# A change to a kernel

A Trainium2 kernel in Tile for eight cores. Each change is traced through the code before it is run; then its result is given, and at the end why.

## The inputs

From the reference program:

~~~python
kernel_name = 'mk_metaformer_d1_conv_nhwc256_f90abe'
~~~

The reference program's inputs, by name, type and shape, before any split over the cores:

~~~text
x: bfloat16 [4, 64, 64, 256]
L0_conv_kernel: bfloat16 [3, 3, 256, 256]
L0_conv_bias: bfloat16 [256]
L0_conv_offset_kernel: bfloat16 [3, 3, 256, 27]
L0_conv_offset_bias: bfloat16 [27]
L0_ffn_router_w: bfloat16 [8, 256]
L0_ffn_w1: bfloat16 [8, 256, 256]
L0_ffn_b1: bfloat16 [8, 256]
L0_ffn_w2: bfloat16 [8, 256, 256]
L0_ffn_b2: bfloat16 [8, 256]
~~~

## The kernel

This version passes the check below.

~~~python
import numpy as np
import concourse.bass as bass
from concourse import mybir
from concourse.libnrt import PhysicalAddress, get_dma_mask_from_physical, logical_to_physical_core_id
from concourse.masks import make_identity
F32 = mybir.dt.float32
BF16 = mybir.dt.bfloat16
FP16 = mybir.dt.float16
I32 = mybir.dt.int32
I16 = mybir.dt.int16
ALU = mybir.AluOpType
ACT = mybir.ActivationFunctionType
AX = mybir.AxisListType
NG = 16
NE = 8
Y_LIM = 4.5
X_LIM = 5.5
def input_shard_spec():
    return {"x": (("core_a", "core_b"), None, None, None)}
def _tables():
    p = np.arange(128)
    c4, r = (p % 64) % 4, p // 64
    k = np.arange(9)
    base = np.zeros((128, 2, 9), np.float32)
    base[:, 0, :] = (r - 0.5)[:, None] + (k // 3 - 1)[None, :]
    base[:, 1, :] = (c4 - 1.5)[:, None] + (k % 3 - 1)[None, :]
    wc = np.zeros((128, 2), np.float32)
    wc[:, 0] = (p % 40) // 4 - 4.5
    wc[:, 1] = 4 * (p // 40) + p % 4 - 5.5
    msk = np.ones((2, 128, 20), np.float32)
    msk[0, :, 0:2] = 0.0
    msk[1, :, 18:20] = 0.0
    org = np.zeros((2, 128, 2, 16), np.float32)
    for hh in range(2):
        org[hh, :, 0, :] = 32 * hh + 2 * np.arange(16)[None, :]
        org[hh, :, 1, :] = (4 * ((p % 64) // 4))[:, None]
    return base, wc, msk, org
def kernel(tc, ins, outs):
    nc = tc.nc
    V, S, T, G, SP = nc.vector, nc.scalar, nc.tensor, nc.gpsimd, nc.sync
    x, out = ins["x"], outs[0]
    pid = nc.partition_id()
    h = pid % 2
    base_np, wc_np, msk_np, org_np = _tables()
    base_d = nc.inline_tensor(base_np, name="t_base")
    wc_d = nc.inline_tensor(wc_np, name="t_wc")
    msk_d = nc.inline_tensor(msk_np, name="t_msk")
    org_d = nc.inline_tensor(org_np, name="t_org")
    from contextlib import ExitStack
    with ExitStack() as st:
        cp = st.enter_context(tc.tile_pool(name="const", bufs=1))
        sp = st.enter_context(tc.tile_pool(name="small", bufs=2))
        dp = st.enter_context(tc.tile_pool(name="dram", bufs=1, space=bass.MemoryType.DRAM))
        pp = st.enter_context(tc.tile_pool(name="psum", bufs=1, space=bass.MemoryType.PSUM))
        wp = st.enter_context(tc.tile_pool(name="work", bufs=2))
        xpad = dp.tile([18, 40, 4, 256], BF16, name="xpad")
        co = dp.tile([NG, 3, 128, 9], FP16, name="co")
        cbd = dp.tile([4, NE * 512], BF16, name="cbd")
        xfull = dp.tile([4096, 256], BF16, name="xfull")
        X = cp.tile([128, 20, 256], BF16, name="X")
        xf = x[0]
        def rows(r0, n):
            return xf[bass.ds(r0, n), :, :].rearrange("(i r) c d -> (r c) i d", r=2)
        SP.dma_start(out=X[:, 0:2, :], in_=rows(28 * h, 4))
        SP.dma_start(out=X[:, 2:6, :], in_=rows(32 * h, 8))
        SP.dma_start(out=X[:, 6:10, :], in_=rows(32 * h + 8, 8))
        SP.dma_start(out=X[:, 10:14, :], in_=rows(32 * h + 16, 8))
        SP.dma_start(out=X[:, 14:18, :], in_=rows(32 * h + 24, 8))
        SP.dma_start(out=X[:, 18:20, :], in_=rows(28 * h + 32, 4))
        msk = cp.tile([128, 20], F32, name="msk")
        S.dma_start(out=msk[:], in_=msk_d[bass.ds(h, 1), :, :].rearrange("o p i -> (o p) i"))
        Wof = cp.tile([128, 18, 27], BF16, name="Wof")
        S.dma_start(out=Wof[:], in_=ins["L0_conv_offset_kernel"].rearrange("a b (h p) f -> p (a b h) f", p=128))
        ob = cp.tile([1, 27], BF16, name="ob")
        S.dma_start(out=ob[:], in_=ins["L0_conv_offset_bias"].rearrange("(o f) -> o f", o=1))
        base = cp.tile([128, 2, 9], F32, name="base")
        S.dma_start(out=base[:], in_=base_d[:, :, :])
        wcs = cp.tile([128, 2], F32, name="wcs")
        S.dma_start(out=wcs[:], in_=wc_d[:, :])
        cb_ = cp.tile([128, 256], BF16, name="cb_")
        S.dma_start(out=cb_[:], in_=ins["L0_conv_bias"].rearrange("(o f) -> o f", o=1).broadcast_to([128, 256]))
        b1r = cp.tile([16, 128], BF16, name="b1r")
        S.dma_start(out=b1r[:], in_=ins["L0_ffn_b1"].rearrange("e (h p) -> (e h) p", p=128))
        b2 = cp.tile([8, 256], BF16, name="b2")
        S.dma_start(out=b2[:], in_=ins["L0_ffn_b2"][:, :])
        rwr = cp.tile([8, 256], BF16, name="rwr")
        S.dma_start(out=rwr[:], in_=ins["L0_ffn_router_w"][:, :])
        ident = cp.tile([128, 128], BF16, name="ident")
        make_identity(nc, ident[:])
        ones = cp.tile([1, 128], BF16, name="ones")
        V.memset(ones[:], 1.0)
        onec = cp.tile([128, 1], BF16, name="onec")
        V.memset(onec[:], 1.0)
        zer = cp.tile([40, 4 * 256], BF16, name="zer")
        V.memset(zer[:], 0.0)
        G.dma_start(out=xpad[0].rearrange("r c d -> r (c d)"), in_=zer[:])
        G.dma_start(out=xpad[17].rearrange("r c d -> r (c d)"), in_=zer[:])
        nwc = cp.tile([128, 2], F32, name="nwc")
        Wc = cp.tile([128, 18, 256], BF16, name="Wc")
        w1 = cp.tile([128, NE, 2, 256], BF16, name="w1")
        w2 = cp.tile([128, NE, 2, 256], BF16, name="w2")
        b1 = cp.tile([128, 16], F32, name="b1")
        rw = cp.tile([128, 2, 8], BF16, name="rw")
        mhalf = cp.tile([128, 8], F32, name="mhalf")
        V.memset(mhalf[:], -0.5)
        def rsqrt_pool(var, n, eps, y):
            ve = sp.tile([128, n], F32, name=f"ve{n}")
            G.tensor_scalar(ve[:], var, eps, None, ALU.add)
            G.tensor_tensor(y, ve[:], mhalf[:, 0:n], ALU.pow)
        def rsqrt(var, n, eps, y):
            ve = sp.tile([128, n], F32, name=f"rs_ve{n}")
            V.tensor_scalar(ve[:], var, eps, None, ALU.add)
            ii = sp.tile([128, n], I32, name=f"rs_i{n}")
            V.tensor_scalar(ii[:], ve[:].bitcast(I32), 1, None, ALU.logical_shift_right)
            V.tensor_scalar(y.bitcast(I32), ii[:], -1.0, float(0x5F3759DF), ALU.mult, ALU.add)
            t = sp.tile([128, n], F32, name=f"rs_t{n}")
            for _ in range(3):
                V.tensor_tensor(t[:], y, y, ALU.mult)
                V.scalar_tensor_tensor(t[:], t[:], -0.5, ve[:], ALU.mult, ALU.mult)
                V.scalar_tensor_tensor(y, t[:], 1.5, y, ALU.add, ALU.mult)
        def layer_norm_tiles(src, dst, n, eps, mask):
            mv = sp.tile([128, n, 2], F32, name=f"mv{n}")
            for i in range(n):
                bs = sp.tile([128, 6], F32, name="bs")
                V.bn_stats(bs[:], src[:, i, :])
                V.bn_aggr(mv[:, i, :], bs[:])
            rstd = sp.tile([128, n], F32, name=f"rstd{n}")
            rsqrt(mv[:, :, 1], n, eps, rstd[:])
            if mask is not None:
                V.tensor_tensor(rstd[:], rstd[:], mask, ALU.mult)
            for i in range(n):
                V.tensor_scalar(dst[:, i, :], src[:, i, :], mv[:, i, 0:1], rstd[:, i:i + 1], ALU.subtract, ALU.mult)
        p1 = tc.tile_pool(name="p1", bufs=1)
        p1s = p1.__enter__()
        xnT = p1s.tile([128, 3, 2, 36, 64], BF16, name="xnT")
        G.memset(xnT[:, 0, :, :, 0:1], 0.0)
        G.memset(xnT[:, 2, :, :, 63:64], 0.0)
        cot = cp.tile([128, NG, 3, 9], FP16, name="cot")
        far = cp.tile([128, 4, 2], F32, name="far")
        xns, pos = {}, {}
        TS = [(0, 5), (5, 10), (10, 15), (15, 20)]
        GS = [(0, 2), (2, 7), (7, 12), (12, 16)]
        mvs, rss, nms = {}, {}, {}
        def a_st(ch):
            t0, t1 = TS[ch]
            n = t1 - t0
            mv = mvs[ch] = sp.tile([128, n, 2], F32, name="mvA")
            bs = sp.tile([128, n, 6], F32, name="bsA")
            for i in range(n):
                V.bn_stats(bs[:, i, :], X[:, t0 + i, :])
            for i in range(n):
                V.bn_aggr(mv[:, i, :], bs[:, i, :])
            rs = rss[ch] = sp.tile([128, n], F32, name="rsA")
            rsqrt_pool(mv[:, :, 1], n, 1e-6, rs[:])
            G.tensor_tensor(rs[:], rs[:], msk[:, t0:t1], ALU.mult)
        def a_xn(ch):
            t0, t1 = TS[ch]
            n, mv, rs = t1 - t0, mvs[ch], rss[ch]
            xn = xns[ch] = p1s.tile([128, n, 256], BF16, name="xn", tag="xn", bufs=4)
            nv = n if ch == 0 else 3
            if nv < n:
                nm = sp.tile([128, n], F32, name="nmA")
                V.scalar_tensor_tensor(nm[:], mv[:, :, 0], -1.0, rs[:], ALU.mult, ALU.mult)
            for i in range(nv):
                V.tensor_scalar(xn[:, i, :], X[:, t0 + i, :], mv[:, i, 0:1], rs[:, i:i + 1], ALU.subtract, ALU.mult)
            for i in range(nv, n):
                S.activation(xn[:, i, :], X[:, t0 + i, :], ACT.Identity, bias=nm[:, i:i + 1], scale=rs[:, i:i + 1])
        def a_xs(ch):
            for i in range(*TS[ch]):
                SP.dma_start(out=xpad[1:17, 2 * i].rearrange("q c d -> q (c d)"), in_=xns[ch][0:64, i - TS[ch][0], :])
        def a_xw(ch):
            for i in range(*TS[ch]):
                G.dma_start(out=xpad[1:17, 2 * i + 1].rearrange("q c d -> q (c d)"), in_=xns[ch][64:128, i - TS[ch][0], :])
        def a_rows(ch):
            tiles = [i for i in range(*TS[ch]) if 1 <= i <= 18]
            return tiles, 2 * tiles[0] - 2, 2 * tiles[-1]
        def a_tp(ch):
            xn = xns[ch]
            tiles, ro, re = a_rows(ch)
            for hh in range(2):
                pt = pp.tile([128, len(tiles), 128], BF16, name="pt", tag="cv", bufs=2)
                for m, i in enumerate(tiles):
                    T.transpose(pt[:, m, :], xn[:, i - TS[ch][0], 128 * hh:128 * hh + 128], ident[:])
                S.copy(xnT[:, 1, hh, ro:re, :], pt[:].rearrange("p n (r c) -> p (n r) c", r=2))
        def a_sh(ch):
            _, ro, re = a_rows(ch)
            for hh in range(2):
                src = xnT[:, 1, hh, ro:re, :]
                V.tensor_copy(xnT[:, 0, hh, ro:re, 1:64], src[:, :, 0:63])
                V.tensor_copy(xnT[:, 2, hh, ro:re, 0:63], src[:, :, 1:64])
        def a_off(ch):
            g0, g1 = GS[ch]
            po = pos[ch] = pp.tile([128, g1 - g0, 27], F32, name="po", tag="ph2", bufs=2)
            for g in range(g0, g1):
                T.matmul(po[:, g - g0, :], lhsT=ones[:], rhs=ob[:], start=True, stop=False)
                n = 0
                for k in range(9):
                    for hh in range(2):
                        n += 1
                        r0 = 2 * g + k // 3 + 1
                        T.matmul(po[:, g - g0, :], lhsT=xnT[:, k % 3, hh, r0:r0 + 2, :], rhs=Wof[:, 2 * k + hh, :],
                                 start=False, stop=(n == 18))
        def a_co(ch):
            g0, g1 = GS[ch]
            m, po = g1 - g0, pos[ch]
            th = sp.tile([128, m, 9], F32, name=f"th{m}")
            S.activation(th[:], po[:, :, 18:27], ACT.Tanh, scale=0.5)
            V.tensor_tensor(cot[:, g0:g1, 0:2, :], po[:, :, 0:18].rearrange("p g (k a) -> p g a k", a=2),
                            base[:].rearrange("p (o a) k -> p o a k", o=1).broadcast_to([128, m, 2, 9]), ALU.add)
            V.tensor_scalar(cot[:, g0:g1, 2, :], th[:], 0.5, 0.5, ALU.mult, ALU.add)
            SP.dma_start(out=co[g0:g1].rearrange("g a p k -> p (g a) k"), in_=cot[:, g0:g1].rearrange("p g a k -> p (g a) k"))
            ab = sp.tile([128, m, 2, 9], FP16, name=f"ab{m}")
            V.tensor_scalar(ab[:].bitcast(I16), cot[:, g0:g1, 0:2, :].bitcast(I16), 0x7FFF, None, ALU.bitwise_and)
            V.tensor_reduce(far[:, ch, :], ab[:].rearrange("p g a k -> p a g k"), axis=AX.XY, op=ALU.max)
        Ss, wins, cobs = {}, {}, {}
        def fetch(g):
            cob = cobs[g] = wp.tile([128, 3, 1152], FP16, name="cob", bufs=5)
            SP.dma_start(out=cob[0:120].rearrange("p a t -> p (a t)"), in_=bass.AP(co.tensor, co[g].offset, [[0, 120], [1, 3456]]))
            win = wins[g] = wp.tile([120, 16, 256], BF16, name="win", bufs=4)
            for d in range(3):
                SP.dma_start(out=win[40 * d:40 * d + 40],
                             in_=xpad[d:d + 16, 2 * g:2 * g + 10].rearrange("q r c d -> (r c) q d"))
        def weights_y(g, M=G):
            cob = cobs[g][0:120]
            V.tensor_scalar(cob[:, 0], cob[:, 0, :], wcs[0:120, 0:1], None, ALU.subtract)
            V.tensor_scalar(cob[:, 0].bitcast(I16), cob[:, 0].bitcast(I16), 0x7FFF, None, ALU.bitwise_and)
            V.tensor_scalar(cob[:, 0], cob[:, 0], 1.0, 1.0, ALU.min, ALU.subtract)
            M.tensor_tensor(cob[:, 0], cob[:, 0], cob[:, 2], ALU.mult)
        def weights_xa(g):
            cob = cobs[g][0:120]
            S.activation(cob[:, 1], cob[:, 1], ACT.Abs, bias=nwc[0:120, 1:2])
        def weights_xb(g):
            cob = cobs[g][0:120]
            V.tensor_scalar(cob[:, 1], cob[:, 1], 1.0, 1.0, ALU.min, ALU.subtract)
        def weights2(g):
            cob = cobs[g][0:120]
            V.tensor_tensor(cob[:, 1], cob[:, 1], cob[:, 0], ALU.mult)
            Ss[g] = cob[:, 1].rearrange("p (r j c k) -> p r j c k", r=2, j=16, c=4)
        bils = {}
        def hats(g, fill=lambda: None):
            win, Sv = wins[g], Ss[g]
            bil = bils[g] = wp.tile([128, 2, 9, 128], BF16, name="bil", bufs=2)
            j0 = 0
            for nj in (6, 5, 5):
                for hh in range(2):
                    ph = pp.tile([128, 512], F32, name="ph", bufs=4)
                    ov = ph[:, 0:72 * nj].rearrange("p (k r j c) -> p r j c k", k=9, r=2, j=nj)
                    for jj in range(nj):
                        T.matmul(ov[:, :, jj], lhsT=win[:, j0 + jj, 128 * hh:128 * hh + 128],
                                 rhs=Sv[:, :, j0 + jj], start=True, stop=True)
                    bo = bil[:, hh].rearrange("p k (r q) -> p (k r) q", r=2)[:, :, 4 * j0:4 * (j0 + nj)]
                    src = ph[:, 0:72 * nj].rearrange("p (k q) -> p k q", q=4 * nj)
                    if hh == 1 and j0 < 11:
                        V.tensor_copy(bo, src)
                    else:
                        S.copy(bo, src)
                    if hh == 1 and j0 < 11:
                        fill()
                j0 += nj
        def far_samples():
            with tc.tile_pool(name="slow", bufs=1) as fp, tc.tile_pool(name="slow2", bufs=2) as f2:
                org = fp.tile([128, 2, 16], F32, name="org")
                SP.dma_start(out=org[:], in_=org_d[bass.ds(h, 1)].rearrange("o p a g -> (o p) a g"))
                with tc.For_i(0, 16, 1) as it:
                    xi = f2.tile([128, 2, 256], BF16, name="xi")
                    SP.dma_start(out=xi[:], in_=xf[bass.ds(it * 4, 4), :, :].rearrange("(i r) c d -> (r c) i d", r=2))
                    xo = f2.tile([128, 2, 256], BF16, name="xo")
                    layer_norm_tiles(xi, xo, 2, 1e-6, None)
                    SP.dma_start(out=xfull[bass.ds(it * 256, 256), :].rearrange("(i p) d -> p i d", p=128), in_=xo[:])
                shp = [128, 16, 9]
                ft = lambda nm: fp.tile(shp, F32, name=nm)
                W, inw, pos = [[None] * 2, [None] * 2], [[None] * 2, [None] * 2], [[None] * 2, [None] * 2]
                for a, (sh, lo, hi) in enumerate(((0.5, -4.0, 5.0), (1.5, -4.0, 7.0))):
                    u, f0, tmp = ft(f"u{a}"), ft(f"f{a}"), ft(f"tmp{a}")
                    V.tensor_scalar(u[:], cot[:, :, a, :], 100.0, -100.0, ALU.min, ALU.max)
                    V.tensor_scalar(u[:], u[:], sh, None, ALU.add)
                    V.tensor_scalar(f0[:], u[:], -0.5, None, ALU.add)
                    V.tensor_scalar(f0[:], f0[:], 12582912.0, None, ALU.add)
                    V.tensor_scalar(f0[:], f0[:], -12582912.0, None, ALU.add)
                    for c in range(2):
                        if c:
                            V.tensor_scalar(f0[:], f0[:], 1.0, None, ALU.add)
                        w, iw, ps = ft(f"w{a}{c}"), ft(f"iw{a}{c}"), ft(f"ps{a}{c}")
                        V.tensor_tensor(w[:], u[:], f0[:], ALU.subtract)
                        V.tensor_scalar(tmp[:], w[:], -1.0, None, ALU.mult)
                        V.tensor_tensor(w[:], w[:], tmp[:], ALU.max)
                        V.tensor_scalar(w[:], w[:], -1.0, 1.0, ALU.mult, ALU.add)
                        V.tensor_scalar(w[:], w[:], 0.0, None, ALU.max)
                        V.tensor_scalar(iw[:], f0[:], lo, None, ALU.is_ge)
                        V.tensor_scalar(tmp[:], f0[:], hi, None, ALU.is_le)
                        V.tensor_tensor(iw[:], iw[:], tmp[:], ALU.mult)
                        V.tensor_tensor(ps[:], f0[:], org[:, a, :].rearrange("p (g o) -> p g o", o=1).broadcast_to(shp), ALU.add)
                        V.tensor_scalar(tmp[:], ps[:], 0.0, None, ALU.is_ge)
                        V.tensor_tensor(w[:], w[:], tmp[:], ALU.mult)
                        V.tensor_scalar(tmp[:], ps[:], 63.0, None, ALU.is_le)
                        V.tensor_tensor(w[:], w[:], tmp[:], ALU.mult)
                        V.tensor_scalar(ps[:], ps[:], 0.0, 63.0, ALU.max, ALU.min)
                        W[a][c], inw[a][c], pos[a][c] = w, iw, ps
                wt = fp.tile([128, 16, 36], F32, name="wt")
                ix = fp.tile([128, 16, 36], I32, name="ix")
                tq = ft("tq")
                for cy in range(2):
                    for cx in range(2):
                        sl = slice(9 * (2 * cy + cx), 9 * (2 * cy + cx) + 9)
                        V.tensor_tensor(tq[:], inw[0][cy][:], inw[1][cx][:], ALU.mult)
                        V.tensor_scalar(tq[:], tq[:], -1.0, 1.0, ALU.mult, ALU.add)
                        V.tensor_tensor(tq[:], tq[:], W[0][cy][:], ALU.mult)
                        V.tensor_tensor(tq[:], tq[:], W[1][cx][:], ALU.mult)
                        V.tensor_tensor(wt[:, :, sl], tq[:], cot[:, :, 2, :], ALU.mult)
                        V.scalar_tensor_tensor(tq[:], pos[0][cy][:], 64.0, pos[1][cx][:], ALU.mult, ALU.add)
                        V.tensor_copy(ix[:, :, sl], tq[:])
                with tc.For_i(0, 16, 1) as it:
                    wg = f2.tile([128, 36], F32, name="wg")
                    V.tensor_copy(wg[:], wt[:, bass.ds(it, 1), :].rearrange("p o q -> p (o q)"))
                    ig = f2.tile([128, 36], I32, name="ig")
                    V.tensor_copy(ig[:], ix[:, bass.ds(it, 1), :].rearrange("p o q -> p (o q)"))
                    pc = pp.tile([128, 256], F32, name="pcs", tag="ph2", bufs=2)
                    for k in range(9):
                        acc = None
                        for c in range(4):
                            q = 9 * c + k
                            gt = f2.tile([128, 256], BF16, name="gt")
                            G.indirect_dma_start(out=gt[:], out_offset=None, in_=xfull[:, :],
                                                 in_offset=bass.IndirectOffsetOnAxis(ap=ig[:, q:q + 1], axis=0))
                            na = f2.tile([128, 256], F32 if c < 3 else BF16, name="ac" if c < 3 else "acb")
                            if c == 0:
                                V.tensor_scalar(na[:], gt[:], wg[:, q:q + 1], None, ALU.mult)
                            else:
                                V.scalar_tensor_tensor(na[:], gt[:], wg[:, q:q + 1], acc[:], ALU.mult, ALU.add)
                            acc = na
                        ptf = pp.tile([128, 2, 128], BF16, name="ptf", tag="ph", bufs=4)
                        for hh in range(2):
                            T.transpose(ptf[:, hh, :], acc[:, 128 * hh:128 * hh + 128], ident[:])
                        sm = f2.tile([128, 2, 128], BF16, name="sm")
                        V.tensor_copy(sm[:], ptf[:])
                        for hh in range(2):
                            T.matmul(pc[:], lhsT=sm[:, hh, :], rhs=Wc[:, 2 * k + hh, :],
                                     start=(k == 0 and hh == 0), stop=(k == 8 and hh == 1))
                    xg = X[:, bass.ds(it + 2, 1), :].rearrange("p o d -> p (o d)")
                    V.tensor_tensor(xg, xg, pc[:], ALU.add)
        ms = st.enter_context(tc.manual_schedule())
        for k in range(3):
            SP.dma_start(out=Wc[:, 6 * k:6 * k + 6, :], in_=ins["L0_conv_kernel"][k].rearrange("b (h p) f -> p (b h) f", p=128))
        a_st(0)
        a_st(1)
        a_xn(0)
        a_xs(0)
        a_xw(0)
        a_tp(0)
        a_st(2)
        a_xn(1)
        a_xs(1)
        a_xw(1)
        a_tp(1)
        a_sh(0)
        a_off(0)
        a_st(3)
        a_xn(2)
        a_tp(2)
        a_co(0)
        fetch(0)
        fetch(1)
        a_xw(2)
        a_sh(1)
        a_off(1)
        G.tensor_scalar(nwc[:], wcs[:], -1.0, None, ALU.mult)
        a_xn(3)
        a_xw(3)
        a_tp(3)
        a_sh(2)
        a_off(2)
        a_sh(3)
        a_off(3)
        a_co(1)
        fetch(2)
        weights_xa(0)
        weights_y(0, V)
        weights_xb(0)
        weights2(0)
        a_co(2)
        a_co(3)
        fm = sp.tile([128, 2], F32, name="fm")
        V.tensor_reduce(fm[:], far[:].rearrange("p c a -> p a c"), axis=AX.X, op=ALU.max)
        fy = sp.tile([128, 1], F32, name="fy")
        V.tensor_scalar(fy[:], fm[:, 0:1], X_LIM - Y_LIM, None, ALU.add)
        fb = sp.tile([128, 1], BF16, name="fb")
        V.tensor_tensor(fy[:], fy[:], fm[:, 1:2], ALU.max)
        V.tensor_scalar(fb[:], fy[:], X_LIM, None, ALU.is_gt)
        hats(0)
        pf = pp.tile([1, 256], F32, name="pf", tag="cv", bufs=2)
        T.matmul(pf[:, 0:1], lhsT=onec[:], rhs=fb[:], start=True, stop=True)
        fi = sp.tile([1, 1], I32, name="fi")
        V.tensor_copy(fi[:], pf[:, 0:1])
        pt = pp.tile([128, 3, 16], BF16, name="ptb", tag="cv", bufs=2)
        T.transpose(pt[:, 0, 0:16], b1r[:], ident[0:16, 0:16])
        T.transpose(pt[:, 1, 0:8], rwr[:, 0:128], ident[0:8, 0:8])
        T.transpose(pt[:, 2, 0:8], rwr[:, 128:256], ident[0:8, 0:8])
        V.tensor_copy(b1[:], pt[:, 0, :])
        V.tensor_copy(rw[:], pt[:, 1:3, 0:8])
        state, toks = {}, {}
        def conv(g, part):
            if part == 0:
                pcs[g] = pp.tile([128, 256], F32, name="pc", tag="cv", bufs=2)
            for n in (range(10) if part == 0 else range(10, 18)):
                T.matmul(pcs[g][:], lhsT=bils[g][:, n % 2, n // 2, :], rhs=Wc[:, n, :], start=(n == 0), stop=(n == 17))
        pcs = {}
        conv(0, 0)
        conv(0, 1)
        weights_xa(1)
        weights_y(1, V)
        weights_xb(1)
        weights2(1)
        weights_xa(2)
        weights_y(2)
        weights_xb(2)
        fetch(3)
        a_xs(2)
        a_xs(3)
        p1.__exit__(None, None, None)
        flag = nc.values_load(fi[0:1, 0:1], min_val=0, max_val=128)
        with tc.If(flag > 0):
            far_samples()
        mp = st.enter_context(tc.tile_pool(name="moe", bufs=2))
        O = [cp.tile([128, 4, 256], BF16, name=f"O{b}") for b in range(4)]
        EV = dp.tile([NG * 8, 128, 256], BF16, name="EV")
        def begin(b):
            state[b] = dict(
                tokT=mp.tile([128, 2, 512], BF16, name="tokT", bufs=3),
                lg=sp.tile([128, 4, 8], F32, name="lg"),
                basef=mp.tile([128, 4, 256], F32, name="basef", bufs=3))
        xbs = {}
        def residual(g):
            xbs[g] = wp.tile([128, 256], F32, name="xb", bufs=3)
            G.tensor_tensor(xbs[g][:], X[:, g + 2, :], cb_[:], ALU.add)
        def ln2(g):
            pc = pcs[g]
            t = wp.tile([128, 256], F32, name="t", bufs=3)
            V.tensor_tensor(t[:], pc[:], xbs[g][:], ALU.add)
            bs = sp.tile([128, 6], F32, name="bs2")
            mv = sp.tile([128, 2], F32, name="mv2")
            V.bn_stats(bs[:], t[:])
            V.bn_aggr(mv[:], bs[:])
            rstd = sp.tile([128, 1], F32, name="rstdB", bufs=3)
            nm = sp.tile([128, 1], F32, name="nm2", bufs=3)
            nmm = sp.tile([128, 1], F32, name="nmm2")
            G.tensor_scalar(nmm[:], mv[:, 0:1], -1.0, None, ALU.mult)
            rsqrt_pool(mv[:, 1:2], 1, 1e-5, rstd[:])
            G.tensor_tensor(nm[:], nmm[:], rstd[:], ALU.mult)
            lns[g] = t, nm, rstd
        lns = {}
        def ln2b(g):
            t, nm, rstd = lns[g]
            tok = toks[g] = wp.tile([128, 256], BF16, name="tok")
            S.activation(tok[:], t[:], ACT.Identity, bias=nm[:], scale=rstd[:])
            G.tensor_tensor(state[g // 4]["basef"][:, g % 4, :], t[:], tok[:], ALU.add)
        def tr(g):
            s, gb, tok = state[g // 4], g % 4, toks[g]
            pt = pp.tile([128, 2, 128], BF16, name="pt2", tag="cv", bufs=2)
            for hh in range(2):
                T.transpose(pt[:, hh, :], tok[:, 128 * hh:128 * hh + 128], ident[:])
            S.copy(s["tokT"][:, :, 128 * gb:128 * gb + 128], pt[:])
        def logits(g):
            s, gb = state[g // 4], g % 4
            pl = pp.tile([128, 8], F32, name="pl", tag="cv", bufs=2)
            for hh in range(2):
                T.matmul(pl[:], lhsT=s["tokT"][:, hh, 128 * gb:128 * gb + 128], rhs=rw[:, hh, :], start=(hh == 0), stop=(hh == 1))
            V.tensor_copy(s["lg"][:, gb, :], pl[:])
        def router(b):
            s = state[b]
            lg = s["lg"]
            bc = lambda ap: ap.broadcast_to([128, 4, 8])
            m8 = sp.tile([128, 4, 8], F32, name="m8")
            for i in range(4):
                V.max(m8[:, i, :], lg[:, i, :])
            d = sp.tile([128, 4, 8], F32, name="d")
            V.tensor_tensor(d[:], lg[:], bc(m8[:, :, 0:1]), ALU.subtract)
            mk = sp.tile([128, 4, 8], F32, name="mk")
            V.tensor_tensor(mk[:], lg[:], bc(m8[:, :, 1:2]), ALU.is_ge)
            th = sp.tile([128, 4, 8], F32, name="th2")
            S.activation(th[:], d[:], ACT.Tanh, scale=0.5)
            den = sp.tile([128, 4, 8], F32, name="den")
            V.tensor_scalar(den[:], th[:], -1.0, 1.0, ALU.mult, ALU.add)
            V.reciprocal(den[:], den[:])
            V.scalar_tensor_tensor(d[:], th[:], 1.0, den[:], ALU.add, ALU.mult)
            em = sp.tile([128, 4, 8], F32, name="em")
            V.tensor_tensor(em[:], d[:], mk[:], ALU.mult)
            z = sp.tile([128, 4, 1], F32, name="z")
            V.tensor_reduce(z[:, :, 0], d[:], axis=AX.X, op=ALU.add)
            z2 = sp.tile([128, 4, 1], F32, name="z2")
            V.tensor_reduce(z2[:, :, 0], em[:], axis=AX.X, op=ALU.add)
            V.scalar_tensor_tensor(z[:], z[:], 1e-12, z2[:], ALU.mult, ALU.max)
            V.reciprocal(z[:], z[:])
            s["comb"] = sp.tile([128, 4, 8], BF16, name="comb")
            V.tensor_tensor(s["comb"][:], em[:], bc(z[:]), ALU.mult)
        def router2(b):
            s = state[b]
            pt = pp.tile([8, 4, 128], BF16, name="pt3", tag="cv", bufs=2)
            for i in range(4):
                T.transpose(pt[:, i, :], s["comb"][:, i, :], ident[:])
            combT = sp.tile([8, 512], BF16, name="combT")
            V.tensor_copy(combT[:], pt[:].rearrange("p a b -> p (a b)"))
            SP.dma_start(out=cbd[b].rearrange("(e t) -> e t", e=8), in_=combT[:])
            CB = mp.tile([128, NE, 512], BF16, name="CB", bufs=2)
            SP.dma_start(out=CB[:].rearrange("p e t -> p (e t)"), in_=bass.AP(cbd.tensor, cbd[b].offset, [[0, 128], [1, NE * 512]]))
            s["CB"], s["combT"] = CB, combT
        late = []
        def flush():
            while late:
                late.pop(0)()
        def moe(b):
            s = state[b]
            HS = []
            for e in range(NE):
                hs = mp.tile([128, 2, 512], BF16, name=f"HS{e}", bufs=1)
                HS.append(hs)
                for hh in range(2):
                    ph2 = pp.tile([128, 512], F32, name="ph2", bufs=2)
                    for dd in range(2):
                        T.matmul(ph2[:], lhsT=w1[:, e, dd, 128 * hh:128 * hh + 128], rhs=s["tokT"][:, dd, :], start=(dd == 0), stop=(dd == 1))
                    hg = wp.tile([128, 512], BF16, name="hg", bufs=4)
                    S.activation(hg[:], ph2[:], ACT.Gelu, bias=b1[:, 2 * e + hh:2 * e + hh + 1])
                    flush()
                    late.append(lambda hs=hs, hh=hh, hg=hg, e=e: V.tensor_tensor(hs[:, hh, :], hg[:], s["CB"][:, e, :], ALU.mult))
                    yield
            flush()
            for i in range(4):
                py = pp.tile([128, 256], F32, name="py", tag="ph2", bufs=2)
                T.matmul(py[:], lhsT=s["combT"][:, 128 * i:128 * i + 128], rhs=b2[:], start=True, stop=False)
                for e in range(NE):
                    for hh in range(2):
                        T.matmul(py[:], lhsT=HS[e][:, hh, 128 * i:128 * i + 128], rhs=w2[:, e, hh, :], start=False, stop=(e == 7 and hh == 1))
                flush()
                late.append(lambda i=i, py=py: V.tensor_tensor(O[b][:, i, :], py[:], s["basef"][:, i, :], ALU.add))
                yield
            flush()
        of = out.rearrange("a b c d -> (a b c d)").rearrange("(g p d) -> g p d", p=128, d=256)
        r0 = pid == 0
        pieces = [(0, 0, 4), (1, 0, 4), (2, 0, 4), (3, 0, 2), (3, 2, 3), (3, 3, 4)]
        with tc.collective(replica_groups=[list(range(8))], shared_outs=[EV[:]], sems=len(pieces)) as cc:
            def send(n):
                flush()
                b, i0, i1 = pieces[n]
                SP.dma_start(out=of[4 * b + i0:4 * b + i1].rearrange("g p d -> p g d"), in_=O[b][:, i0:i1, :], cond=r0)
                for arm in tc.SwitchCoreId([mybir.EngineType.Pool], n=128):
                    rank = arm.logical % 8
                    if rank == 0:
                        if n == 0:
                            cc.wait_entry_barrier(synchronizes=[EV[:]])
                        cc.wait_inc(cc.sems[n], 3 * 16 + 4 * 8, acquire=[EV[:]])
                        continue
                    dst = logical_to_physical_core_id(arm.logical - rank, arm.node_id_4)
                    pa = PhysicalAddress.from_phys(dst, node_id=arm.node_id_4)
                    g = 16 * rank + 4 * b
                    cc.remote_dma(EV[g + i0:g + i1].rearrange("g p d -> p g d"), O[b][:, i0:i1, :],
                                  remote_sem=cc.sems[n], pid=pa.pnc, routing_id=pa.rid,
                                  dma_engine_mask=get_dma_mask_from_physical(int(arm) % 128, dst))
            def collect(n):
                b, i0, i1 = pieces[n]
                sl = lambda t: t.rearrange("(r g) p d -> r g p d", r=8)[1:8, 4 * b + i0:4 * b + i1].rearrange("r g p d -> r (g p d)")
                SP.dma_start(out=sl(of), in_=sl(EV[:]), cond=r0)
            gens = []
            def fill():
                while gens:
                    try:
                        next(gens[0])
                        return
                    except StopIteration:
                        gens.pop(0)
            sends = {0: 10, 1: 14}
            collects = {0: 12, 1: 16}
            for g in range(NG + 1):
                if g + 4 < NG:
                    fetch(g + 4)
                if g == 1:
                    SP.dma_start(out=w1[:].rearrange("p e h f -> p (e h) f"), in_=ins["L0_ffn_w1"].rearrange("e (h p) f -> p (e h) f", p=128))
                if g == 3:
                    SP.dma_start(out=w2[:].rearrange("p e h f -> p (e h) f"), in_=ins["L0_ffn_w2"].rearrange("e (h p) f -> p (e h) f", p=128))
                if g % 4 == 0 and g < NG:
                    begin(g // 4)
                if 0 < g and g + 2 < NG:
                    weights2(g + 2)
                if g in (6, 10, 14):
                    gens.append(moe((g - 6) // 4))
                if g + 1 < NG:
                    hats(g + 1, fill)
                if g % 4 == 1 and g > 1:
                    router2(g // 4 - 1)
                if 0 < g and g + 3 < NG:
                    weights_y(g + 3)
                if 1 <= g:
                    ln2b(g - 1)
                if 0 < g < NG:
                    conv(g, 0)
                if g >= 1:
                    tr(g - 1)
                if 0 < g < NG:
                    conv(g, 1)
                if g < NG:
                    if g == 0:
                        residual(0)
                    ln2(g)
                    if g + 1 < NG:
                        residual(g + 1)
                if g == 0:
                    weights2(2)
                    weights_y(3)
                if g + 3 < NG:
                    weights_xa(g + 3)
                fill()
                if g >= 1:
                    logits(g - 1)
                if g + 3 < NG:
                    weights_xb(g + 3)
                fill()
                if g >= 1 and g % 4 == 0:
                    router(g // 4 - 1)
                fill()
                for n in sends:
                    if sends[n] == g:
                        send(n)
                for n in collects:
                    if collects[n] == g:
                        collect(n)
                fill()
            for _ in range(3):
                fill()
            router2(3)
            while gens:
                fill()
            gens.append(moe(3))
            fill()
            send(2)
            for _ in range(17):
                fill()
            collect(2)
            send(3)
            fill()
            send(4)
            collect(3)
            fill()
            send(5)
            collect(4)
            collect(5)
~~~

## The check

Each version is built for the chip and then run in the instruction-level simulator with its race detector on. The run must end, and the outputs must be finite and agree with the reference within bounds. A version can fail by a data race, a semaphore race, a deadlock, NaN or inf, wrong values, a read of memory that it has not written, or a refusal by the build. The simulator fills memory that was never written with NaN and refuses most reads of bytes that still belong to an earlier tile. Tile gives a tile its slot at its first write; tiles of one tag take their slots in the order in which the code first writes them, while other ready work may be reordered; a deadlock over slots is found when the kernel is built.

## Change 1, to the kernel above

~~~diff
--- before.py
+++ after.py
@@ -215,17 +215,20 @@
         Ss, wins, cobs = {}, {}, {}
         def fetch(g):
             cob = cobs[g] = wp.tile([128, 3, 1152], FP16, name="cob", bufs=5)
-            SP.dma_start(out=cob[0:120].rearrange("p a t -> p (a t)"), in_=bass.AP(co.tensor, co[g].offset, [[0, 120], [1, 3456]]))
+            SP.dma_start(out=cob[0:1].rearrange("p a t -> p (a t)"), in_=bass.AP(co.tensor, co[g].offset, [[3456, 1], [1, 3456]]))
             win = wins[g] = wp.tile([120, 16, 256], BF16, name="win", bufs=4)
             for d in range(3):
                 SP.dma_start(out=win[40 * d:40 * d + 40],
                              in_=xpad[d:d + 16, 2 * g:2 * g + 10].rearrange("q r c d -> (r c) q d"))
-        def weights_y(g, M=G):
+        def spread(g):
+            c = cobs[g]
+            G.partition_broadcast(c[0:120].rearrange("p a t -> p (a t)"), c[0:1].rearrange("p a t -> p (a t)"), channels=120)
+        def weights_y(g):
             cob = cobs[g][0:120]
             V.tensor_scalar(cob[:, 0], cob[:, 0, :], wcs[0:120, 0:1], None, ALU.subtract)
             V.tensor_scalar(cob[:, 0].bitcast(I16), cob[:, 0].bitcast(I16), 0x7FFF, None, ALU.bitwise_and)
             V.tensor_scalar(cob[:, 0], cob[:, 0], 1.0, 1.0, ALU.min, ALU.subtract)
-            M.tensor_tensor(cob[:, 0], cob[:, 0], cob[:, 2], ALU.mult)
+            V.tensor_tensor(cob[:, 0], cob[:, 0], cob[:, 2], ALU.mult)
         def weights_xa(g):
             cob = cobs[g][0:120]
             S.activation(cob[:, 1], cob[:, 1], ACT.Abs, bias=nwc[0:120, 1:2])
@@ -341,6 +344,8 @@
         ms = st.enter_context(tc.manual_schedule())
         for k in range(3):
             SP.dma_start(out=Wc[:, 6 * k:6 * k + 6, :], in_=ins["L0_conv_kernel"][k].rearrange("b (h p) f -> p (b h) f", p=128))
+        SP.dma_start(out=w1[:].rearrange("p e h f -> p (e h) f"), in_=ins["L0_ffn_w1"].rearrange("e (h p) f -> p (e h) f", p=128))
+        SP.dma_start(out=w2[:].rearrange("p e h f -> p (e h) f"), in_=ins["L0_ffn_w2"].rearrange("e (h p) f -> p (e h) f", p=128))
         a_st(0)
         a_st(1)
         a_xn(0)
@@ -360,12 +365,12 @@
         a_co(0)
         fetch(0)
         fetch(1)
-        a_xw(2)
         a_sh(1)
         a_off(1)
         G.tensor_scalar(nwc[:], wcs[:], -1.0, None, ALU.mult)
+        spread(0)
+        spread(1)
         a_xn(3)
-        a_xw(3)
         a_tp(3)
         a_sh(2)
         a_off(2)
@@ -374,7 +379,7 @@
         a_co(1)
         fetch(2)
         weights_xa(0)
-        weights_y(0, V)
+        weights_y(0)
         weights_xb(0)
         weights2(0)
         a_co(2)
@@ -407,15 +412,19 @@
         conv(0, 0)
         conv(0, 1)
         weights_xa(1)
-        weights_y(1, V)
+        weights_y(1)
         weights_xb(1)
         weights2(1)
         weights_xa(2)
         weights_y(2)
         weights_xb(2)
         fetch(3)
+        spread(2)
         a_xs(2)
         a_xs(3)
+        a_xw(2)
+        a_xw(3)
+        spread(3)
         p1.__exit__(None, None, None)
         flag = nc.values_load(fi[0:1, 0:1], min_val=0, max_val=128)
         with tc.If(flag > 0):
@@ -571,10 +580,6 @@
             for g in range(NG + 1):
                 if g + 4 < NG:
                     fetch(g + 4)
-                if g == 1:
-                    SP.dma_start(out=w1[:].rearrange("p e h f -> p (e h) f"), in_=ins["L0_ffn_w1"].rearrange("e (h p) f -> p (e h) f", p=128))
-                if g == 3:
-                    SP.dma_start(out=w2[:].rearrange("p e h f -> p (e h) f"), in_=ins["L0_ffn_w2"].rearrange("e (h p) f -> p (e h) f", p=128))
                 if g % 4 == 0 and g < NG:
                     begin(g // 4)
                 if 0 < g and g + 2 < NG:
@@ -601,6 +606,8 @@
                     ln2(g)
                     if g + 1 < NG:
                         residual(g + 1)
+                    if g + 4 < NG:
+                        spread(g + 4)
                 if g == 0:
                     weights2(2)
                     weights_y(3)
~~~

### Trace

1. Hunks in order.
- `fetch`: the `cob` load now writes partition 0 only (3456 FP16 values) instead of 120 partitions. Tag `cob` keeps 5 slots.
- New `spread(g)`: a Pool `partition_broadcast` from `c[0:1]` to `c[0:120]`, in place.
- `weights_y` loses `M`; its last multiply is always on Vector.
- `w1` and `w2` loads move from the loop (g = 1, 3) to just after the `Wc` loads.
- `a_xw(2)` and `a_xw(3)` leave the chunk sequence; `spread(0)` and `spread(1)` enter after `nwc`.
- `weights_y(0)` and `weights_y(1)` drop their argument.
- After `fetch(3)`: `spread(2)`, the two `a_xs`, the two `a_xw`, then `spread(3)`.
- The loop gains `spread(g + 4)` after `residual(g + 1)`.

2. Source pattern of the load. `[[3456, 1], [1, 3456]]` from `co[g].offset` covers 3 x 128 x 9 = 3456 elements, exactly one group. The destination `cob[0:1]` flattens 3 x 1152 = 3456. The shapes agree. What changes is coverage: partitions 1 to 119 of the tile now have `spread(g)` as their only writer before the weight functions.

3. Operands of `spread`. Both sides are SBUF FP16, so the ban on GpSimd touching PSUM is not involved. The input lies inside the output: partition 0 is rewritten with its own value. Partitions 0 to 119 span several Q7 cores, which the Trainium skill's GPSIMD reference warns are not ordered with each other across consecutive Pool instructions. Here Tile sees `cob` as a dependency and places semaphores, and consumers are on Vector and Scalar. Whether the library form of `partition_broadcast` has further dtype or overlap rules is not stated by the Trainium skill; the code shows none.

4. Does every weight computation follow its spread? This is the central question, taken per group.
- Group 0: `fetch(0)`, then `spread(0)` after `nwc`, then `weights_xa(0)`, `weights_y(0)`, `weights_xb(0)`. Ordered.
- Group 1: `fetch(1)`, `spread(1)`, and `weights_xa(1)` only after `conv(0, 1)`. Ordered.
- Group 2: `fetch(2)` follows `a_co(1)`. Next come `weights_xa(2)`, `weights_y(2)`, `weights_xb(2)`, then `fetch(3)`, and only then `spread(2)`. The weight functions stand before the spread.
- Group 3: `spread(3)` is before the loop; `weights_y(3)` and `weights_xa(3)` run at g = 0. Ordered.
- Group 4: `fetch(4)` and `spread(4)` at g = 0; `weights_y(4)` at g = 1. Ordered.
- Middle, group 9: spread at g = 5, `weights_y(9)` at g = 6. Ordered.
- Last, group 15: spread at g = 11, `weights_y(15)` at g = 12. Ordered.

Only group 2 is out of order.

5. Follow group 2. `weights_xa(2)` runs `S.activation(cob[:, 1], cob[:, 1], ACT.Abs, ...)` with `cob = cobs[2][0:120]`. The only earlier write to that tile is the `fetch(2)` DMA, on partition 0. Could the scheduler lift `spread(2)` ahead? Its read of `c[0:1]` and its write of `c[0:120]` overlap what `weights_xa(2)` and `weights_y(2)` write and read, and dependencies follow the order of the code, so the spread stays behind them. The read of partitions 1 to 119 comes first on every schedule.

6. What do those bytes hold? Tag `cob` has 5 slots and group 2 is the third first write, so its slot has had no earlier `cob` tile. Pool `work` was opened before `p1`, and no SBUF pool has closed by that point (`p1.__exit__` comes later). The bytes of partitions 1 to 119 were therefore never written and are NaN-filled. `weights_xa(2)` reads 119 partitions of 1152 such values; `weights_y(2)` does the same for planes 0 and 2.

7. Would the damage survive if that read were tolerated? `spread(2)` then copies partition 0, already transformed with `wcs` row 0 (-4.5, -5.5), over all 120 partitions. `weights2(2)` at g = 0 multiplies those, so every window position gets the weight of position 0. Group 2 would be finite and wrong, which puts the later symptom at wrong values rather than NaN in the output.

8. Moved `a_xw(2)`, `a_xw(3)`. Does any fetch read `xpad` rows before they are written? `fetch(3)` reads rows 6 to 15, so tile index i up to 7, inside chunk 1 (5 to 9). `fetch(4)` reads rows 8 to 17, i up to 8; `fetch(5)` i up to 9; `fetch(6)`, at g = 2, needs i = 10 from chunk 2. Both chunk 2 writes precede the loop. The sources `xns[2]` and `xns[3]` have 4 `xn` slots for 4 chunks and are read before `p1.__exit__`. No fault in this move.

9. Moved `w1`, `w2`. The tiles are in `const` with one buffer, allocated before, and the first reader is `moe(0)` at g = 6. Earlier loading only lengthens the SP queue; nothing else uses those bytes.

10. Slots in the loop. `fetch(g + 4)` at trip g takes the `cob` slot of tile g - 1; at g = 1 that is group 0, whose last reader `hats(0)` precedes the loop. `spread(5)` then waits only for that DMA on Pool. At g = 11, `fetch(15)` takes group 10's slot, whose `hats(10)` was issued at g = 9. No cycle appears.

11. `weights_y` on Vector: three SBUF FP16 operands, all starting at partition 0, hence one quadrant, so the held and hang clause for differing quadrants is not met.

12. Weighing. The one certain fault is group 2: `weights_xa(2)` reads partitions 1 to 119 of `cobs[2]` before `spread(2)` writes them. It occurs on every schedule and before any output. NaN on the way and wrong values are its later faces; the access itself is a read of never-written memory. The forecast is a failure of that kind, with some doubt over which face is reported.

Verdict before the run: it reads memory that it has not written, or goes out of bounds (chance of passing: 3 in 100).

### Result

The version read memory that it had not written, or went out of bounds.

~~~text
concourse.bass_interp.WorkerFailure: Worker process crashed during simulation: 1 (exit code 1), 2 (exit code 1), 3 (exit code 1), 4 (exit code 1), 5 (exit code 1), 6 (exit code 1), 7 (exit code 1), 8 (exit code 1)
Worker 1 raised RuntimeError: Attempt to read data for sbuf tensor cob_705 (id: 61) accessed memory that's partially uninitialized
(The other workers' errors are in this exception's `raised`, and on stderr.)
~~~

## Trying a fix

Steps 4 to 6 found it: the tile behind cob_705 is most likely cobs[2], whose partitions 1 to 119 weights_xa(2) reads before spread(2) fills them, hence "partially uninitialized" in all eight workers. The repair must place spread(2) between fetch(2) and weights_xa(2).

~~~diff
--- before.py
+++ after.py
@@ -416,9 +416,9 @@
         weights_xb(1)
         weights2(1)
+        spread(2)
         weights_xa(2)
         weights_y(2)
         weights_xb(2)
         fetch(3)
-        spread(2)
         a_xs(2)
         a_xs(3)
~~~

With spread(2) first, all 120 partitions hold raw offsets before any weight function touches group 2, and every other group already had that order. The number of spreads and the slots stay as they are, and fetch(2) stands well before the new place, so no cycle arises. The remaining risk is a fault hidden by the early stop, such as a rule of partition_broadcast on its overlapping operands. Chance of passing: 85 in 100.

The patched version passed the check.

The pass confirms that the early read of group 2 was the only fault the check saw; no chip run was made. It is a cure: the weights now read broadcast data, and no part of the change is given up. By the code, a place directly after `fetch(2)` would serve too. The cause says "in all eight workers": all eight crashed, but only worker 1's error text is printed.

## Why change 1 failed

The deciding rule is the simulator's: most reads of bytes never written are refused, this activation's among them, and Tile keeps overlapping accesses in code order, so a late `spread(2)` cannot fill them in time. Before the change, `[[0, 120], [1, 3456]]` filled all 120 partitions in the load itself, so any weight function after `fetch(2)` was safe.

By the code a chip would be harmed (not run): the late spread copies partition 0, already transformed with -4.5 and -5.5, over all 120 partitions, giving group 2 wrong sampling weights.

The trace in hindsight. Step 4 decided it, by placing every group's spread against its weights; steps 5 and 6 carried group 2 to the refused read. Recounted and holding: 3456 = 3 x 128 x 9, 119 unwritten partitions, spreads of groups 9 and 15 at g = 5 and 11, row ranges of `fetch(3)` to `fetch(6)`, slot of group 10 reused at g = 11. The patched version's pass settles, for the simulator only, step 3's doubt about the in-place `partition_broadcast`; it also shows no fault in what steps 8 to 11 examine, which no run tested alone. Step 7's finite wrong weights remain not run.

To carry over. When a load that filled all partitions is split into a one-partition load plus a separate broadcast, check for every index, the hand-placed prologue ones above all, that the broadcast stands before the first reader of any partition that only the broadcast fills, and before anything rewrites the partition that it copies.
